# A change to a kernel

A Trainium2 kernel in Tile for eight cores. Each change is traced through the code before it is run; then its result is given, and at the end why.

## The inputs

From the reference program:

~~~python
kernel_name = 'mk_metaformer_d1_conv_nchw384_0df0a3'
~~~

The reference program's inputs, by name, type and shape, before any split over the cores:

~~~text
x: bfloat16 [8, 384, 32, 32]
L0_conv_qkv_w: bfloat16 [384, 1152]
L0_conv_qkv_b: bfloat16 [1152]
L0_conv_proj_w: bfloat16 [384, 384]
L0_conv_proj_b: bfloat16 [384]
L0_conv_mlp_w1: bfloat16 [2, 192]
L0_conv_mlp_b1: bfloat16 [192]
L0_conv_mlp_w2: bfloat16 [192, 8]
L0_conv_mlp_b2: bfloat16 [8]
L0_ffn_W1: bfloat16 [1536, 384]
L0_ffn_b1: bfloat16 [1536]
L0_ffn_W2: bfloat16 [384, 1536]
L0_ffn_b2: bfloat16 [384]
~~~

## The kernel

This version passes the check below.

~~~python
from contextlib import ExitStack
import ml_dtypes
import numpy as np
import concourse.bass as bass
from concourse import mybir
from concourse.libnrt import PhysicalAddress, get_dma_mask_from_physical, logical_to_physical_core_id
F = mybir.dt.float32
B = mybir.dt.bfloat16
ACT = mybir.ActivationFunctionType
ALU = mybir.AluOpType
AX = mybir.AxisListType
ET = mybir.EngineType
LIM = 127.99999
SC = 48.0 ** -0.5
def input_shard_spec():
    return {"x": (("core_a", "core_b", "hbm"), None, None, None)}
def fl(ap):
    return ap.rearrange("p a b -> p (a b)")
def _consts():
    u, cc = np.meshgrid(31.0 - np.arange(63), 31.0 - np.arange(64), indexing="ij")
    rel = np.stack([u.reshape(-1), cc.reshape(-1), np.full(4032, 31.0)]).astype(ml_dtypes.bfloat16)
    return rel
def kernel(tc, ins, outs):
    nc = tc.nc
    x = ins["x"]
    qkv_w, qkv_b = ins["L0_conv_qkv_w"], ins["L0_conv_qkv_b"]
    proj_w, proj_b = ins["L0_conv_proj_w"], ins["L0_conv_proj_b"]
    mw1, mb1, mw2 = ins["L0_conv_mlp_w1"], ins["L0_conv_mlp_b1"], ins["L0_conv_mlp_w2"]
    W1, b1, W2, b2 = ins["L0_ffn_W1"], ins["L0_ffn_b1"], ins["L0_ffn_W2"], ins["L0_ffn_b2"]
    egrid = nc.dram_tensor("egrid", [8, 4032], B)
    reld = nc.inline_tensor(_consts(), "reltab")
    idd = nc.inline_tensor(np.eye(128, dtype=np.float32), "ident")
    idbd = nc.inline_tensor(np.eye(128).astype(ml_dtypes.bfloat16), "identb")
    pid = nc.sync.partition_id()
    with tc.sbuf_pool(name="c", bufs=1) as c, tc.sbuf_pool(name="w", bufs=2) as w, \
            tc.psum_pool(name="s", bufs=3) as psS, tc.psum_pool(name="pv", bufs=1) as psV, \
            tc.psum_pool(name="mi", bufs=1) as psM, ExitStack() as st:
        early = st.enter_context(ExitStack())
        ep = early.enter_context(tc.sbuf_pool(name="early", bufs=1))
        ms = st.enter_context(tc.manual_schedule(
            engines={ET.PE, ET.Activation, ET.DVE, ET.Pool, ET.SP}))
        ones = c.tile([128, 128], B, name="ones")
        nc.vector.memset(ones[:], 1.0)
        warm = c.tile([128, 512], B, name="warm")
        nc.vector.memset(warm[:], 1.0)
        rel = ep.tile([128, 4032], B, name="rel")
        w1s = c.tile([128, 192], B, name="w1s")
        for g in range(2):
            nc.sync.dma_start(out=w1s[32 * g:32 * g + 2], in_=mw1[:, :])
            nc.sync.dma_start(out=w1s[32 * g + 2:32 * g + 3], in_=mb1[:].unsqueeze(0))
            nc.gpsimd.dma_start(out=rel[32 * g:32 * g + 3], in_=reld[:, :])
        xt = c.tile([128, 3, 1024], B, name="xt")
        xv = x[0].rearrange("(k p) h w -> p k (h w)", p=128)
        for n in range(2):
            nc.scalar.dma_start(out=xt[:, :, n * 512:(n + 1) * 512], in_=xv[:, :, n * 512:(n + 1) * 512])
        nc.scalar.preload_act_table_set("gelu_and_others")
        idb = c.tile([128, 128], B, name="idb")
        nc.sync.dma_start(out=idb[:], in_=idbd[:, :])
        w2b = c.tile([128, 3, 8], B, name="w2b")
        nc.vector.memset(w2b[:], 0.0)
        wraw = c.tile([128, 3, 1152], B, name="wraw")
        nc.sync.dma_start(out=wraw[:], in_=qkv_w[:, :].rearrange("(k p) n -> p k n", p=128))
        nc.sync.dma_start(out=w2b[:, 0], in_=mw2[0:128, :])
        nc.sync.dma_start(out=w2b[0:64, 1], in_=mw2[128:192, :])
        nc.sync.dma_start(out=w2b[64:128, 2], in_=mw2[128:192, :])
        bqb = c.tile([128, 8], B, name="bqb")
        nc.vector.memset(bqb[:], 0.0)
        for hh in range(2):
            nc.sync.dma_start(
                out=bqb[hh * 64:hh * 64 + 48, 0:4],
                in_=qkv_b[0:384].rearrange("(j e d) -> e d j", e=2, d=48)[hh])
        idf = c.tile([128, 128], F, name="idf")
        nc.sync.dma_start(out=idf[:], in_=idd[:, :])
        w1t = c.tile([128, 3, 1536], B, name="w1t")
        nc.sync.dma_start_transpose(out=w1t[:], in_=W1[:, :])
        w2t = c.tile([128, 12, 384], B, name="w2t")
        nc.sync.dma_start_transpose(out=w2t[:], in_=W2[:, :])
        for hh in range(2):
            nc.sync.dma_start(
                out=bqb[hh * 64:hh * 64 + 48, 4:8],
                in_=qkv_b[768:1152].rearrange("(j e d) -> e d j", e=2, d=48)[hh])
        small = c.tile([128, 18], B, name="small")
        nc.sync.dma_start(out=small[:, 0:3], in_=proj_b[:].rearrange("(k p) -> p k", p=128))
        nc.sync.dma_start(out=small[:, 3:6], in_=b2[:].rearrange("(k p) -> p k", p=128))
        nc.sync.dma_start(out=small[:, 6:18], in_=b1[:].rearrange("(k p) -> p k", p=128))
        onesf = c.tile([1, 128], F, name="onesf")
        nc.vector.memset(onesf[:], 1.0)
        mhalf = c.tile([128, 4], F, name="mhalf")
        nc.vector.memset(mhalf[:], -0.5)
        w2f = c.tile([128, 3, 32], F, name="w2f")
        nc.vector.memset(w2f[:], 0.0)
        qT = [c.tile([128, 1024], B, name=f"qT{j}") for j in range(4)]
        kT = [c.tile([128, 1024], B, name=f"kT{j}") for j in range(4)]
        vs = [c.tile([128, 8, 2, 64], B, name=f"vs{j}") for j in range(4)]
        wqk = [c.tile([128, 3, 2, 2, 64], B, name=f"wqk{j}") for j in range(4)]
        for j in range(4):
            nc.vector.memset(wqk[j][:, :, :, :, 48:64], 0.0)
            nc.vector.memset(vs[j][:, :, :, 48:64], 1.0)
        wp = c.tile([128, 4, 384], B, name="wp")
        nc.gpsimd.memset(wp[:], 0.0)
        xn = c.tile([128, 3, 1024], B, name="xn", tag="xn")
        hidA = ep.tile([128, 4, 1008], F, name="hidA")
        hidB = ep.tile([128, 2, 1008], F, name="hidB")
        def warmup(ap, n):
            for _ in range(n):
                nc.tensor.matmul(ap, lhsT=ones[:], rhs=warm[:], start=True, stop=True)
        def relmm(i, pre):
            ps = psS.tile([128, 2, 512], F, name="ps", tag="s")
            warmup(ps[:, 0], pre)
            for e in range(1 if i < 4 else 2):
                for m in range(2):
                    g = slice(32 * m, 32 * m + 3)
                    if i < 4:
                        o = i * 1008 + m * 504
                        nc.tensor.matmul(ps[:, m, 0:504], lhsT=w1s[g, 0:128], rhs=rel[g, o:o + 504],
                                         start=True, stop=True)
                    else:
                        o = (2 * e + i - 4) * 1008 + m * 504
                        nc.tensor.matmul(ps[64 * e:64 * e + 64, m, 0:504], lhsT=w1s[g, 128:192],
                                         rhs=rel[g, o:o + 504], start=True, stop=True, skip_group_check=True)
            dst = hidA[:, i] if i < 4 else hidB[:, i - 4]
            nc.scalar.activation(dst.rearrange("p (m f) -> p m f", m=2), ps[:, :, 0:504], ACT.Gelu, scale=1.0 / 31.0)
        gp = []
        def gridmm(kc):
            for m in range(2):
                for q in range(4):
                    hid = hidA[:, q] if kc == 0 else hidB[:, q % 2]
                    nc.tensor.matmul(gp[m][32 * q:32 * q + 32, 0:504], lhsT=w2f[:, 0 if kc == 0 else 1 + q // 2],
                                     rhs=hid[:, m * 504:m * 504 + 504],
                                     start=(kc == 0), stop=(kc == 1), skip_group_check=True)
        def ln_sq(src, n):
            sq = w.tile([128, 3, 512], B, name="sq", tag="sq")
            sl = slice(n * 512, (n + 1) * 512)
            nc.vector.tensor_tensor(sq[:], src[:, :, sl], src[:, :, sl], op=ALU.mult)
            return sq
        def ln_sum(src, n, sq, pool, tag):
            ps = pool.tile([128, 512], F, name="lns", tag=tag)
            for i in range(4):
                for k in range(3):
                    o = n * 512 + i * 128
                    nc.tensor.matmul(ps[:, i:i + 1], lhsT=src[:, k, o:o + 128], rhs=ones[:, 0:1],
                                     start=(k == 0), stop=(k == 2), skip_group_check=True)
            for i in range(4):
                for k in range(3):
                    nc.tensor.matmul(ps[:, 4 + i:5 + i], lhsT=sq[:, k, i * 128:(i + 1) * 128], rhs=ones[:, 0:1],
                                     start=(k == 0), stop=(k == 2), skip_group_check=True)
            return ps
        def ln_small(ps, eps):
            s8 = w.tile([128, 8], F, name="s8", tag="s8")
            nc.vector.tensor_scalar(s8[:], ps[:, 0:8], 1.0 / 384.0, None, op0=ALU.mult)
            hl = w.tile([128, 12], B, name="hl", tag="hl")
            nc.vector.tensor_copy(hl[:, 0:4], s8[:, 0:4])
            nc.vector.tensor_tensor(hl[:, 4:8], s8[:, 0:4], hl[:, 0:4], op=ALU.subtract)
            m2 = w.tile([128, 4], F, name="m2", tag="m2")
            nc.vector.tensor_tensor(m2[:], s8[:, 0:4], s8[:, 0:4], op=ALU.mult)
            var = w.tile([128, 4], F, name="var", tag="var")
            nc.vector.tensor_tensor(var[:], s8[:, 4:8], m2[:], op=ALU.subtract)
            nc.vector.tensor_scalar(var[:], var[:], 0.0, eps, op0=ALU.max, op1=ALU.add)
            nc.gpsimd.tensor_tensor(hl[:, 8:12], var[:], mhalf[:], op=ALU.pow)
            return hl
        def bcol(ap):
            return ap.broadcast_to([128, 128])
        def ln_bm(hl, mb):
            for i in range(4):
                o = mb[:, i * 128:(i + 1) * 128]
                nc.tensor.matmul(o, lhsT=bcol(hl[:, i:i + 1]), rhs=idb[:], start=True, stop=False, skip_group_check=True)
                nc.tensor.matmul(o, lhsT=bcol(hl[:, 4 + i:5 + i]), rhs=idb[:], start=False, stop=True, skip_group_check=True)
        def ln_br(hl, rb):
            for i in range(4):
                nc.tensor.matmul(rb[:, i * 128:(i + 1) * 128], lhsT=bcol(hl[:, 8 + i:9 + i]), rhs=idb[:],
                                 start=True, stop=True, skip_group_check=True)
        def ln_d(src, n, mb):
            d = w.tile([128, 3, 512], B, name="d", tag="d")
            nc.vector.tensor_tensor(d[:], src[:, :, n * 512:(n + 1) * 512], mb.unsqueeze(1).broadcast_to([128, 3, 512]),
                                    op=ALU.subtract)
            return d
        def ln_r(rb, act):
            rs = w.tile([128, 512], B, name="rs", tag="rs")
            if act:
                nc.scalar.activation(rs[:], rb, ACT.Copy)
            else:
                nc.vector.tensor_copy(rs[:], rb)
            return rs
        def ln_m(dst, n, d, rs):
            nc.vector.tensor_tensor(dst[:, :, n * 512:(n + 1) * 512], d[:], rs[:].unsqueeze(1).broadcast_to([128, 3, 512]),
                                    op=ALU.mult)
        def wpad(j):
            for t in range(2):
                nc.gpsimd.tensor_copy(wqk[j][:, :, t, :, 0:48],
                                      wraw[:, :, t * 384 + j * 96:t * 384 + j * 96 + 96].rearrange("p k (e d) -> p k e d", e=2))
        def rev(n):
            hi = 1023 - n * 512
            lo = hi - 512
            return slice(hi, lo if lo >= 0 else None, -1)
        def qk_mm(j, t, n, ps):
            for k in range(3):
                nc.tensor.matmul(ps, lhsT=fl(wqk[j][:, k, t]), rhs=xn[:, k, n * 512:(n + 1) * 512],
                                 start=(k == 0), stop=(k == 2))
        wps = psM.tile([128, 512], F, name="wps", tag="mi")
        warmup(wps[:], 8)
        bqf = c.tile([128, 4], F, name="bqf")
        sq0 = ln_sq(xt, 0)
        sq1 = ln_sq(xt, 1)
        relmm(0, 0)
        relmm(1, 2)
        relmm(2, 2)
        st0 = ln_sum(xt, 0, sq0, psM, "mi")
        hl0 = ln_small(st0, 1e-6)
        relmm(3, 2)
        st1 = ln_sum(xt, 1, sq1, psV, "pv")
        hl1 = ln_small(st1, 1e-6)
        mb0 = psS.tile([128, 2, 512], F, name="mb0", tag="s")
        warmup(mb0[:, 0], 2)
        ln_bm(hl0, mb0[:, 0])
        d0 = ln_d(xt, 0, mb0[:, 0])
        relmm(4, 2)
        relmm(5, 2)
        wpad(0)
        ln_br(hl0, mb0[:, 1])
        rs0 = ln_r(mb0[:, 1], False)
        ln_m(xn, 0, d0, rs0)
        nc.vector.tensor_copy(w2f[:, :, 0:8], w2b[:])
        nc.vector.tensor_copy(bqf[:], bqb[:, 0:4])
        gp.append(psV.tile([128, 512], F, name="gp0", tag="pv"))
        gp.append(psM.tile([128, 512], F, name="gp1", tag="mi"))
        warmup(gp[1][:], 3)
        gridmm(0)
        nc.scalar.preload_act_table_set("natural_log_exp_and_others")
        kq0 = psS.tile([128, 2, 512], F, name="kq0", tag="s")
        warmup(kq0[:, 0], 1)
        qk_mm(0, 1, 0, kq0[:, 0])
        qk_mm(0, 0, 0, kq0[:, 1])
        nc.scalar.activation(kT[0][:, 0:512], kq0[:, 0], ACT.Copy)
        nc.scalar.activation(qT[0][:, rev(0)], kq0[:, 1], ACT.Identity, bias=bqf[:, 0:1])
        gridmm(1)
        gm = c.tile([128, 2], F, name="gm")
        for m in range(2):
            nc.vector.tensor_reduce(gm[:, m:m + 1], gp[m][:, 0:504], AX.X, ALU.max)
        nc.vector.tensor_tensor(gm[:, 0:1], gm[:, 0:1], gm[:, 1:2], op=ALU.max)
        for j in range(1, 4):
            wpad(j)
        smf = c.tile([128, 18], F, name="smf")
        pbf, b2f, b1f = smf[:, 0:3], smf[:, 3:6], smf[:, 6:18]
        for hh in range(2):
            nc.sync.dma_start(
                out=wp[hh * 64:hh * 64 + 48],
                in_=proj_w[:, :].rearrange("(j e d) n -> e d j n", e=2, d=48)[hh])
        early.close()
        att = st.enter_context(ExitStack())
        ptp = att.enter_context(tc.sbuf_pool(name="pt", bufs=20, reuse_waits="tile"))
        ea = att.enter_context(tc.sbuf_pool(name="ea", bufs=1, reuse_waits="tile"))
        E = [ea.tile([128, 2, 63, 32], B, name=f"E{j}") for j in range(4)]
        gr = c.tile([1, 32], F, name="gr")
        gr4 = c.tile([1, 4, 32], F, name="gr4")
        nbias = c.tile([128, 1], F, name="nbias")
        eg = c.tile([128, 2, 504], B, name="eg")
        def gmax():
            tp = psS.tile([128, 2, 512], F, name="tp", tag="s")
            nc.tensor.transpose(tp[0:1, 0, 0:128], gm[:, 0:1], idf[:])
            nc.vector.tensor_reduce(gr[:], tp[0:1, 0, 0:128].rearrange("p (q h) -> p h q", q=4), AX.X, ALU.max)
            nc.vector.tensor_copy(gr4[:], gr[:].unsqueeze(1).broadcast_to([1, 4, 32]))
            nc.tensor.matmul(tp[:, 1, 0:1], lhsT=fl(gr4[:]), rhs=onesf[0:1, 0:1], start=True, stop=True)
            nc.vector.tensor_scalar(nbias[:], tp[:, 1, 0:1], -1.0, 66.0, op0=ALU.mult, op1=ALU.add)
            mb1 = psS.tile([128, 2, 512], F, name="mb1", tag="s")
            ln_bm(hl1, mb1[:, 0])
            ln_br(hl1, mb1[:, 1])
            d1 = ln_d(xt, 1, mb1[:, 0])
            rs1 = ln_r(mb1[:, 1], False)
            ln_m(xn, 1, d1, rs1)
        def egrid_exp():
            for m in range(2):
                nc.scalar.activation(eg[:, m], gp[m][:, 0:504], ACT.Exp, bias=nbias[:, 0:1])
            for q in range(4):
                (nc.sync if q % 2 else nc.scalar).dma_start(out=egrid[:, q * 1008:(q + 1) * 1008],
                                                            in_=fl(eg[32 * q:32 * q + 8]))
            for lo, hi in ((16, 32), (32, 60), (0, 16)):
                for e in range(2):
                    for a in range(4):
                        (nc.scalar if lo == 16 and e else nc.sync).dma_start(
                            out=E[0][32 * a:32 * a + 32, e, lo:hi],
                            in_=bass.AP(tensor=egrid, offset=e * 4032 + (a + lo) * 64,
                                        ap=[[1, 32], [64, hi - lo], [1, 32]]))
            for j in range(1, 4):
                for a in range(4):
                    nc.sync.dma_start(
                        out=E[j][32 * a:32 * a + 32].rearrange("p e r w -> p (e r) w")[:, 0:123],
                        in_=bass.AP(tensor=egrid, offset=2 * j * 4032 + a * 64, ap=[[1, 32], [64, 123], [1, 32]]))
        def kq1():
            ps = psS.tile([128, 2, 512], F, name="kq1", tag="s")
            qk_mm(0, 1, 1, ps[:, 0])
            qk_mm(0, 0, 1, ps[:, 1])
            nc.vector.tensor_copy(kT[0][:, 512:1024], ps[:, 0])
            nc.vector.tensor_scalar(qT[0][:, rev(1)], ps[:, 1], bqf[:, 0:1], None, op0=ALU.add)
        def mi_tile(pv):
            if pv:
                return psV.tile([128, 512], F, name="mip", tag="pv")
            return psM.tile([128, 512], F, name="mim", tag="mi")
        def q_proj(j, n, pv=False):
            ps = mi_tile(pv)
            qk_mm(j, 0, n, ps[:])
            return lambda: nc.vector.tensor_scalar(qT[j][:, rev(n)], ps[:], bqf[:, j:j + 1], None, op0=ALU.add)
        def k_proj(j, n, pv=False):
            ps = mi_tile(pv)
            qk_mm(j, 1, n, ps[:])
            return lambda: nc.vector.tensor_copy(kT[j][:, n * 512:(n + 1) * 512], ps[:])
        def v_proj(j, n, pv=False):
            ps = mi_tile(pv)
            for i in range(4):
                kt = 4 * n + i
                for k in range(3):
                    nc.tensor.matmul(ps[:, i * 96:(i + 1) * 96], lhsT=xn[:, k, kt * 128:(kt + 1) * 128],
                                     rhs=wraw[:, k, 768 + j * 96:864 + j * 96], start=(k == 0), stop=(k == 2),
                                     skip_group_check=True)
            return lambda: nc.vector.tensor_copy(vs[j][:, 4 * n:4 * n + 4, :, 0:48],
                                                 ps[:, 0:384].rearrange("p (t e d) -> p t e d", t=4, e=2))
        oT = [c.tile([128, 1024], B, name=f"oT{j}") for j in range(4)]
        def norm_a(j, n, pv):
            ou = w.tile([128, 512], B, name="ou", tag="ou")
            nc.vector.tensor_copy(ou[:], pv[:])
            return ou
        def norm_b(ou):
            lp = psV.tile([128, 512], F, name="lp", tag="pv")
            for q in range(4):
                nc.tensor.matmul(lp[:, 2 * q:2 * q + 2], lhsT=ou[:, q * 128:(q + 1) * 128], rhs=sel[:],
                                 start=True, stop=True, skip_group_check=True)
            return lp
        def norm_c(lp):
            lr = w.tile([128, 8], F, name="lr", tag="lr")
            nc.vector.reciprocal(lr[:], lp[:, 0:8])
            lb = w.tile([128, 8], B, name="lb", tag="lb")
            nc.vector.tensor_copy(lb[:], lr[:])
            return lb
        def norm_d(lb):
            rb = psV.tile([128, 512], F, name="rb", tag="pv")
            for q in range(4):
                for hh in range(2):
                    nc.tensor.matmul(rb[64 * hh:64 * hh + 64, q * 128:(q + 1) * 128],
                                     lhsT=lb[:, 2 * q + hh:2 * q + hh + 1].broadcast_to([128, 64]), rhs=idb[:],
                                     start=True, stop=True, skip_group_check=True)
            return rb
        def norm_e(j, n, rb, ou):
            nc.vector.tensor_tensor(oT[j][:, rev(1 - n)], rb[:], ou[:], op=ALU.mult)
        nm1 = c.tile([128, 5], F, name="nm1")
        nm2 = c.tile([128, 5], F, name="nm2")
        def bin_mean1(g, pv=False):
            ps = mi_tile(pv)
            for k in range(3):
                nc.tensor.matmul(ps[:, 0:307], lhsT=ones[:], rhs=w1t[:, k, g * 307:(g + 1) * 307], start=(k == 0), stop=(k == 2))
            return lambda: nc.vector.tensor_reduce(nm1[:, g:g + 1], ps[:, 0:307], AX.X, ALU.add)
        def bin_mean2(pv=False):
            ps = mi_tile(pv)
            for k in range(12):
                nc.tensor.matmul(ps[:, 0:380], lhsT=ones[:], rhs=w2t[:, k, 0:380], start=(k == 0), stop=(k == 11))
            return lambda: nc.vector.tensor_reduce(nm2[:, 0:5], ps[:, 0:380].rearrange("p (g f) -> p g f", g=5), AX.X, ALU.add)
        def bin_scale(nm, cnt):
            nc.vector.tensor_scalar(nm[:], nm[:], 1.0 / cnt, None, op0=ALU.mult)
        def bin_apply(wt, g, gs, nm):
            v = wt[:, :, g * gs:(g + 1) * gs]
            nc.vector.tensor_scalar(v, v, nm[:, g:g + 1], 1e30, op0=ALU.subtract, op1=ALU.mult)
            nc.vector.tensor_scalar(v, v, 1.0, -1.0, op0=ALU.min, op1=ALU.max)
        def vbias(pv=False):
            ps = mi_tile(pv)
            for m in range(3):
                for j in range(4):
                    nc.tensor.matmul(ps[:, m:m + 1], lhsT=wp[:, j, m * 128:(m + 1) * 128], rhs=bqb[:, 4 + j:5 + j],
                                     start=(j == 0), stop=(j == 3), skip_group_check=True)
            def ev():
                nc.vector.tensor_copy(smf[:], small[:])
                nc.vector.tensor_tensor(pbf, pbf, ps[:, 0:3], op=ALU.add)
            return ev
        t = c.tile([128, 3, 1024], B, name="t")
        tn = c.tile([128, 3, 1024], B, name="tn", tag="xn")
        def proj(n, m):
            ps = psS.tile([128, 512], F, name="psp", tag="s")
            sl = slice(n * 512, (n + 1) * 512)
            if n == 0:
                warmup(ps[:], 2)
            nc.tensor.matmul(ps[:], lhsT=idb[:], rhs=xt[:, m, sl], start=True, stop=False)
            for j in range(4):
                nc.tensor.matmul(ps[:], lhsT=wp[:, j, m * 128:(m + 1) * 128], rhs=oT[j][:, sl],
                                 start=False, stop=(j == 3))
            nc.scalar.activation(t[:, m, sl], ps[:], ACT.Identity, bias=pbf[:, m:m + 1])
        l2 = {}
        def ln2_a(n):
            sl = slice(n * 512, (n + 1) * 512)
            sq = w.tile([128, 3, 512], B, name="sq", tag="sq")
            nc.scalar.activation(sq[:], t[:, :, sl], ACT.Square)
            st_ = ln_sum(t, n, sq, psM, "mi")
            l2[n] = ln_small(st_, 1e-5)
        def ln2_b(n):
            mb = psS.tile([128, 2, 512], F, name="mb2", tag="s")
            ln_bm(l2[n], mb[:, 0])
            ln_br(l2[n], mb[:, 1])
            d = ln_d(t, n, mb[:, 0])
            rs = ln_r(mb[:, 1], True)
            ln_m(tn, n, d, rs)
        units = [(j, n, kt) for j in range(4) for n in range(2) for kt in range(8)]
        N = len(units)
        C = N // 2
        fill, dve = {}, {}
        def at(step, f, *a):
            fill.setdefault(step, []).append((f, a))
        def dv(step, f, *a):
            dve.setdefault(step, []).append((f, a))
        at(1, v_proj, 0, 0)
        at(1, v_proj, 0, 1, True)
        at(2, q_proj, 1, 0)
        at(2, k_proj, 1, 0, True)
        at(3, k_proj, 1, 1)
        at(3, q_proj, 1, 1, True)
        at(4, v_proj, 1, 0)
        at(4, v_proj, 1, 1, True)
        for g, cc_ in enumerate((5, 6, 7, 14, 15)):
            at(cc_, bin_mean1, g)
        at(7, bin_mean2)
        dv(9, bin_scale, nm2, 76.0 * 1536.0)
        dv(17, bin_scale, nm1, 307.0 * 384.0)
        for j in (2, 3):
            b0 = 8 * (j - 1)
            for i, (f, n) in enumerate(((q_proj, 0), (k_proj, 0), (k_proj, 1), (v_proj, 0), (v_proj, 1), (q_proj, 1))):
                at(b0 + i, f, j, n)
        at(22, vbias)
        for g in range(5):
            dv((10, 12, 14, 15, 18)[g], bin_apply, w2t, g, 76, nm2)
            dv((20, 22, 23, 24, 25)[g], bin_apply, w1t, g, 307, nm1)
        stile, ptile, pvt = {}, {}, {}
        def qk(i):
            j, n, kt = units[i]
            s = psS.tile([128, 2, 512], F, name="s", tag="s")
            qo = 512 * (1 - n)
            for hh in range(2):
                r = slice(64 * hh, 64 * hh + 64)
                nc.tensor.matmul(s[:, hh], lhsT=kT[j][r, kt * 128:(kt + 1) * 128], rhs=qT[j][r, qo:qo + 512],
                                 start=True, stop=True)
            stile[i] = s
        def soft(i):
            p = ptp.tile([128, 2, 512], B, name="p")
            nc.scalar.activation(p[:], stile.pop(i)[:], ACT.Exp, scale=SC)
            ptile[i] = p
        def mult(i):
            j, n, kt = units[i]
            p = ptile[i]
            ro = 4 * kt + 16 * (1 - n)
            ew = E[j][:, :, ro:ro + 16].rearrange("p e a b -> p e (a b)")
            (nc.gpsimd if i % 8 in (0, 2, 5) else nc.vector).tensor_tensor(p[:], p[:], ew, op=ALU.mult)
        def pvm(i):
            j, n, kt = units[i]
            if kt == 0:
                pvt[j, n] = psV.tile([128, 512], F, name="pv", tag="pv")
            pv = pvt[j, n]
            p = ptile.pop(i)
            for hh in range(2):
                nc.tensor.matmul(pv[64 * hh:64 * hh + 64, :], lhsT=vs[j][:, kt, hh], rhs=p[:, hh],
                                 start=(kt == 0), stop=(kt == 7), skip_group_check=True)
        qk(0)
        qk(1)
        gmax()
        nc.vector.memset(w1t[:, :, 1535:1536], 0.0)
        nc.vector.memset(w2t[:, :, 380:384], 0.0)
        sel = c.tile([128, 2], B, name="sel")
        nc.vector.tensor_copy(sel[:, 0:1], idf[:, 48:49])
        nc.vector.tensor_copy(sel[:, 1:2], idf[:, 112:113])
        MS = 5
        evs, nstate = [], None
        nmul = npv = 0
        mulcy = {}
        cy = 0
        while npv < N - 4 or nstate:
            if cy < C:
                soft(2 * cy)
                soft(2 * cy + 1)
                if cy == 0:
                    kq1()
                    egrid_exp()
                if cy + 1 < C:
                    qk(2 * cy + 2)
                    qk(2 * cy + 3)
            for f in evs:
                f()
            evs = []
            for f, a in dve.pop(cy, []):
                f(*a)
            todo = []
            if cy >= MS:
                cap = min(N, 2 * cy)
                todo = list(range(nmul, min(cap, nmul + 4)))
            step = nstate[0] if nstate else 0
            if step == 1:
                nstate[3] = norm_a(nstate[1], nstate[2], pvt.pop((nstate[1], nstate[2])))
            elif step == 2:
                lb = norm_c(nstate[4])
                rb = norm_d(lb)
            for i in todo[:1]:
                mult(i)
                mulcy[i] = cy
            if step == 2:
                norm_e(nstate[1], nstate[2], rb, nstate[3])
            for i in todo[1:]:
                mult(i)
                mulcy[i] = cy
            nmul += len(todo)
            fs = fill.pop(cy, [])
            for f, a in fs:
                evs.append(f(*a))
            if step == 1:
                nstate[4] = norm_b(nstate[3])
                nstate[0] = 2
            else:
                done = None
                if step == 2:
                    done = nstate
                    nstate = None
                if npv < N and npv + 3 in mulcy and mulcy[npv + 3] < cy + (1 if cy >= C else 0):
                    for i in range(npv, npv + 4):
                        pvm(i)
                    npv += 4
                    j, n, kt = units[npv - 1]
                    if kt == 7:
                        nstate = [1, j, n, None, None]
            cy += 1
        for i in range(nmul, N):
            mult(i)
        for i in range(npv, N):
            pvm(i)
        ou = norm_a(3, 1, pvt.pop((3, 1)))
        lp = norm_b(ou)
        lb = norm_c(lp)
        proj(0, 0)
        rb = norm_d(lb)
        norm_e(3, 1, rb, ou)
        proj(0, 1)
        proj(0, 2)
        for m in range(3):
            proj(1, m)
            if m == 0:
                ln2_a(0)
        ln2_b(0)
        ln2_a(1)
        att.close()
        lt = st.enter_context(tc.sbuf_pool(name="late", bufs=1, reuse_waits="tile"))
        def gscale(mx, mult, tag):
            mx1 = c.tile([128, 1], F, name="mx1" + tag)
            nc.vector.tensor_reduce(mx1[:], mx[:], AX.X, ALU.max)
            tp = psS.tile([128, 512], F, name="tpg", tag="s")
            nc.tensor.transpose(tp[0:1, 0:128], mx1[:], idf[:])
            g = c.tile([1, 4], F, name="g" + tag)
            nc.vector.tensor_reduce(g[:, 0:1], tp[0:1, 0:128], AX.X, ALU.max)
            nc.vector.tensor_scalar(g[:, 1:2], g[:, 0:1], 1e-5, 1.0 / 128.0, op0=ALU.add, op1=ALU.mult)
            nc.vector.reciprocal(g[:, 2:3], g[:, 1:2])
            gb = psS.tile([128, 512], F, name="gb", tag="s")
            nc.tensor.matmul(gb[:, 0:1], lhsT=onesf[0:1, :], rhs=g[:, 2:3], start=True, stop=True)
            s = c.tile([128, 1], F, name="s" + tag)
            if mult is None:
                nc.vector.tensor_copy(s[:], gb[:, 0:1])
            else:
                nc.vector.tensor_tensor(s[:], gb[:, 0:1], mult[:], op=ALU.mult)
            return s
        y = lt.tile([128, 12, 1024], B, name="y")
        mx = c.tile([128, 24], F, name="mx")
        def ffn1(n, m, i):
            pool, tag = ((psS, "s"), (psS, "s"), (psS, "s"), (psV, "pv"))[i % 4]
            sl = slice(n * 512, (n + 1) * 512)
            ps = pool.tile([128, 512], F, name="psf", tag=tag)
            for k in range(3):
                nc.tensor.matmul(ps[:], lhsT=w1t[:, k, m * 128:(m + 1) * 128], rhs=tn[:, k, sl],
                                 start=(k == 0), stop=(k == 2))
            nc.scalar.activation(y[:, m, sl], ps[:], ACT.Identity, bias=b1f[:, m:m + 1])
            nc.vector.tensor_reduce(mx[:, 12 * n + m:12 * n + m + 1], y[:, m, sl], AX.X, ALU.max, apply_absolute_value=True)
        for m in range(2):
            ffn1(0, m, m)
        ln2_b(1)
        ev57 = lt.tile([128, 3, 3072], B, name="ev57")
        def sends(cc, items):
            for arm in tc.SwitchCoreId([ET.Pool], n=512):
                r = arm.logical % 8
                def phys(q):
                    return logical_to_physical_core_id(arm.logical - r + q, arm.node_id_4, trn_type="TRN2")
                dst = phys(0)
                pa = PhysicalAddress.from_phys(dst)
                total = {}
                if all(q != r for q, *_ in items):
                    cc.wait_entry_barrier(synchronizes=[items[0][1]])
                for q, d_ap, s_ap, k in items:
                    mask = get_dma_mask_from_physical(phys(q), dst)
                    total.setdefault(k, [0, []])
                    total[k][0] += bin(mask).count("1")
                    total[k][1].append(d_ap)
                    if q == r:
                        cc.remote_dma(d_ap, s_ap, remote_sem=cc.sems[k], pid=pa.pnc, routing_id=pa.rid,
                                      dma_engine_mask=mask)
                if r == 0:
                    for k, (n, aps) in total.items():
                        cc.wait_inc(cc.sems[k], n, acquire=aps)
        ev = [lt.tile([128, 5, 512], B, name=f"ev{i}") for i in range(6)]
        cc = st.enter_context(tc.collective(replica_groups=[list(range(8))],
                                            shared_outs=[ev57[:]] + [e[:] for e in ev], sems=7))
        sends(cc, [(5 + r, ev57[:, r], fl(t[:]), 6) for r in range(3)])
        for k in tc.Switch({ET.SP: pid}, 8):
            if k == 0:
                for r in range(3):
                    nc.sync.dma_start(out=outs[0][5 + r].rearrange("(k p) h w -> p k (h w)", p=128),
                                      in_=ev57[:, r].rearrange("p (k f) -> p k f", k=3))
        for i in range(2, 24):
            ffn1(i // 12, i % 12, i)
        nc.scalar.preload_act_table_set("gelu_and_others")
        s1 = gscale(mx, None, "1")
        accs = [psS.tile([128, 2, 512], F, name=f"acc{o}", tag="s") for o in range(2)]
        acc = [accs[0][:, 0], accs[0][:, 1], accs[1][:, 0], accs[1][:, 1],
               psV.tile([128, 512], F, name="acc2", tag="pv")[:], psM.tile([128, 512], F, name="acc3", tag="mi")[:]]
        warmup(acc[4], 6)
        warmup(acc[5], 6)
        def ffn2(m, o, n):
            nc.tensor.matmul(acc[2 * o + n], lhsT=w2t[:, m, o * 128:(o + 1) * 128], rhs=y[:, m, n * 512:(n + 1) * 512],
                             start=(m == 0), stop=(m == 11))
        for m in range(12):
            nc.scalar.activation(y[:, m], y[:, m], ACT.Gelu, scale=s1[:, 0:1])
            nc.vector.tensor_scalar(y[:, m], y[:, m], LIM, None, op0=ALU.min)
            if m < 6:
                for o in range(3):
                    for n in range(2):
                        ffn2(m, o, n)
        pieces = [(o, n) for o in range(3) for n in range(2)]
        z = [lt.tile([128, 512], F, name=f"z{i}") for i in range(6)]
        ob = [lt.tile([128, 512], B, name=f"ob{i}") for i in range(6)]
        mz = c.tile([128, 6], F, name="mz")
        def zev(i):
            nc.scalar.activation(z[i][:], acc[i], ACT.Identity, bias=b2f[:, i // 2:i // 2 + 1])
            nc.vector.tensor_reduce(mz[:, i:i + 1], z[i][:], AX.X, ALU.max, apply_absolute_value=True)
        for i, (o, n) in enumerate(pieces):
            for m in range(6, 12):
                ffn2(m, o, n)
            if i in (1, 3):
                zev(i - 1)
            if i in (1, 3, 4, 5):
                zev(i)
        s2 = gscale(mz, None, "2")
        for i, (o, n) in enumerate(pieces):
            nc.vector.tensor_scalar(z[i][:], z[i][:], s2[:, 0:1], LIM, op0=ALU.mult, op1=ALU.min)
            nc.vector.scalar_tensor_tensor(ob[i][:], in0=z[i][:], scalar=-LIM, in1=t[:, o, n * 512:(n + 1) * 512],
                                           op0=ALU.max, op1=ALU.add)
        for grp in ((0, 1), (2, 3), (4, 5)):
            sends(cc, [(r, ev[i][:, r], ob[i][:], i) for i in grp for r in range(5)])
        for k in tc.Switch({ET.SP: pid}, 8):
            if k == 0:
                for i, (o, n) in enumerate(pieces):
                    nc.sync.dma_start(
                        out=outs[0][0:5, o * 128:(o + 1) * 128].rearrange(
                            "r p h w -> p r (h w)")[:, :, n * 512:(n + 1) * 512],
                        in_=ev[i][:])
~~~

## The check

Each version is built for the chip and then run in the instruction-level simulator with its race detector on. The run must end, and the outputs must be finite and agree with the reference within bounds. A version can fail by a data race, a semaphore race, a deadlock, NaN or inf, wrong values, a read of memory that it has not written, or a refusal by the build. The simulator fills memory that was never written with NaN and refuses most reads of bytes that still belong to an earlier tile. Tile gives a tile its slot at its first write; tiles of one tag take their slots in the order in which the code first writes them, while other ready work may be reordered; a deadlock over slots is found when the kernel is built. The race detector takes semaphore waits and drains, with what follows from them, as order. Queue order serves between TensorE's matmuls and transposes, except in the row-tile case below; on another engine it does not order a compute instruction's write after an earlier compute instruction's read, whatever the distance. It also counts as data races, when nothing orders them, two engines on one PSUM bank and 32-partition quadrant, reads included; two matmuls from different row tiles of one tiling mode into one bank and quadrant; and two Pool instructions in which different Q7 cores both read or both write the same 16 partitions, the cores being counted from each operand's start partition. A wait on an engine's compute instruction covers its earlier compute instructions. Most reads of SBUF or PSUM bytes last written under another tensor's name are refused, padding included.

## Change 1, to the kernel above

~~~diff
--- before.py
+++ after.py
@@ -11,6 +11,7 @@
 AX = mybir.AxisListType
 ET = mybir.EngineType
 LIM = 127.99999
+SHIFT = 60.0
 SC = 48.0 ** -0.5
 def input_shard_spec():
     return {"x": (("core_a", "core_b", "hbm"), None, None, None)}
@@ -28,6 +29,7 @@
     mw1, mb1, mw2 = ins["L0_conv_mlp_w1"], ins["L0_conv_mlp_b1"], ins["L0_conv_mlp_w2"]
     W1, b1, W2, b2 = ins["L0_ffn_W1"], ins["L0_ffn_b1"], ins["L0_ffn_W2"], ins["L0_ffn_b2"]
     egrid = nc.dram_tensor("egrid", [8, 4032], B)
+    bgrid = nc.dram_tensor("bgrid", [8, 4032], F)
     reld = nc.inline_tensor(_consts(), "reltab")
     idd = nc.inline_tensor(np.eye(128, dtype=np.float32), "ident")
     idbd = nc.inline_tensor(np.eye(128).astype(ml_dtypes.bfloat16), "identb")
@@ -251,6 +253,7 @@
         ea = att.enter_context(tc.sbuf_pool(name="ea", bufs=1, reuse_waits="tile"))
         E = [ea.tile([128, 2, 63, 32], B, name=f"E{j}") for j in range(4)]
         gr = c.tile([1, 32], F, name="gr")
+        gz = c.tile([128, 1], F, name="gz")
         gr4 = c.tile([1, 4, 32], F, name="gr4")
         nbias = c.tile([128, 1], F, name="nbias")
         eg = c.tile([128, 2, 504], B, name="eg")
@@ -260,7 +263,8 @@
             nc.vector.tensor_reduce(gr[:], tp[0:1, 0, 0:128].rearrange("p (q h) -> p h q", q=4), AX.X, ALU.max)
             nc.vector.tensor_copy(gr4[:], gr[:].unsqueeze(1).broadcast_to([1, 4, 32]))
             nc.tensor.matmul(tp[:, 1, 0:1], lhsT=fl(gr4[:]), rhs=onesf[0:1, 0:1], start=True, stop=True)
-            nc.vector.tensor_scalar(nbias[:], tp[:, 1, 0:1], -1.0, 66.0, op0=ALU.mult, op1=ALU.add)
+            nc.vector.tensor_scalar(nbias[:], tp[:, 1, 0:1], -1.0, SHIFT, op0=ALU.mult, op1=ALU.add)
+            nc.vector.tensor_copy(gz[:], gp[1][:, 503:504])
             mb1 = psS.tile([128, 2, 512], F, name="mb1", tag="s")
             ln_bm(hl1, mb1[:, 0])
             ln_br(hl1, mb1[:, 1])
@@ -340,6 +344,49 @@
             return rb
         def norm_e(j, n, rb, ou):
             nc.vector.tensor_tensor(oT[j][:, rev(1 - n)], rb[:], ou[:], op=ALU.mult)
+        nq = c.tile([128, 4, 2], F, name="nq")
+        nqf = c.tile([128, 2], F, name="nqf")
+        chk = c.tile([1, 8], F, name="chk")
+        flag = c.tile([1, 1], mybir.dt.int32, name="flag")
+        def norms_sq(j):
+            sqs = []
+            for i, src in enumerate((qT[j], kT[j])):
+                sq = w.tile([128, 1024], B, name=f"nsq{i}", tag=f"nsq{i}")
+                nc.vector.tensor_tensor(sq[:], src[:], src[:], op=ALU.mult)
+                sqs.append(sq)
+            nsq[j] = sqs
+        def norms_mm(j, pv=False):
+            ps = mi_tile(pv)
+            for i, sq in enumerate(nsq.pop(j)):
+                for b in range(8):
+                    o = 16 * i + 2 * b
+                    nc.tensor.matmul(ps[:, o:o + 2], lhsT=sq[:, b * 128:(b + 1) * 128], rhs=hsel[:],
+                                     start=True, stop=True, skip_group_check=True)
+            return lambda: nc.vector.tensor_reduce(nq[:, j], ps[:, 0:32].rearrange("p (i f) -> p i f", i=2), AX.X, ALU.max)
+        nsq = {}
+        def check_a(pv=False):
+            nc.vector.tensor_reduce(nqf[:], nq[:].rearrange("p j i -> p i j"), AX.X, ALU.max)
+            ps = mi_tile(pv)
+            nc.tensor.transpose(ps[0:1, 0:128], nqf[:, 0:1], idf[:])
+            nc.tensor.transpose(ps[0:1, 128:256], nqf[:, 1:2], idf[:])
+            nc.tensor.transpose(ps[0:1, 256:384], gz[:], idf[:])
+            def ev():
+                nc.vector.tensor_reduce(chk[:, 0:2], ps[0:1, 0:256].rearrange("p (i f) -> p i f", i=2), AX.X, ALU.max)
+                dd = c.tile([1, 8], F, name="dd")
+                nc.vector.tensor_tensor(dd[:], gr[:, 0:8], ps[0:1, 288:296], op=ALU.subtract)
+                nc.vector.tensor_reduce(chk[:, 2:3], dd[:], AX.X, ALU.max)
+                nc.vector.tensor_scalar(chk[:, 3:4], chk[:, 0:1], chk[:, 1:2], SC * SC, op0=ALU.mult, op1=ALU.mult)
+                nc.vector.tensor_scalar(chk[:, 2:3], chk[:, 2:3], -1.0, SHIFT + 71.0, op0=ALU.mult, op1=ALU.add)
+                nc.vector.tensor_scalar(chk[:, 2:3], chk[:, 2:3], 0.0, None, op0=ALU.max)
+                nc.vector.tensor_tensor(chk[:, 4:5], chk[:, 2:3], chk[:, 2:3], op=ALU.mult)
+                nc.vector.tensor_scalar(chk[:, 5:6], chk[:, 3:4], 4.0, chk[:, 4:5], op0=ALU.mult, op1=ALU.subtract)
+                nc.vector.tensor_scalar(chk[:, 6:7], chk[:, 3:4], -400.0, chk[:, 5:6], op0=ALU.add, op1=ALU.max)
+                nc.vector.tensor_scalar(chk[:, 7:8], chk[:, 6:7], 0.0, None, op0=ALU.is_gt)
+                nc.vector.tensor_copy(flag[:], chk[:, 7:8])
+            return ev
+        def check_load():
+            flagv.append(nc.values_load(flag[:], engines=(ET.PE, ET.Activation, ET.DVE, ET.Pool, ET.SP), min_val=0, max_val=1))
+        flagv = []
         nm1 = c.tile([128, 5], F, name="nm1")
         nm2 = c.tile([128, 5], F, name="nm2")
         def bin_mean1(g, pv=False):
@@ -394,6 +441,65 @@
             d = ln_d(t, n, mb[:, 0])
             rs = ln_r(mb[:, 1], True)
             ln_m(tn, n, d, rs)
+        def exact_attention():
+            with tc.sbuf_pool(name="xa", bufs=1) as xa, tc.sbuf_pool(name="xw", bufs=2) as xw:
+                relx = xa.tile([128, 4032], B, name="relx")
+                hA = xa.tile([128, 1008], F, name="hA")
+                bgs = xa.tile([128, 2, 504], F, name="bgs")
+                gx = [psV.tile([128, 512], F, name="gx0", tag="pv"), psM.tile([128, 512], F, name="gx1", tag="mi")]
+                nc.sync.dma_start(out=relx[0:3], in_=reld[:, :])
+                for q in range(4):
+                    for half in range(2):
+                        ch = 128 if half == 0 else 64
+                        ps = psS.tile([128, 2, 512], F, name="psx", tag="s")
+                        for m in range(2):
+                            o = q * 1008 + m * 504
+                            nc.tensor.matmul(ps[0:ch, m, 0:504], lhsT=w1s[0:3, half * 128:half * 128 + ch],
+                                             rhs=relx[0:3, o:o + 504], start=True, stop=True)
+                        nc.scalar.activation(hA[0:ch].rearrange("p (m f) -> p m f", m=2), ps[0:ch, :, 0:504], ACT.Gelu,
+                                             scale=1.0 / 31.0)
+                        for m in range(2):
+                            nc.tensor.matmul(gx[m][32 * q:32 * q + 32, 0:504], lhsT=w2f[0:ch, half],
+                                             rhs=hA[0:ch, m * 504:m * 504 + 504], start=(half == 0), stop=(half == 1),
+                                             skip_group_check=True)
+                for m in range(2):
+                    nc.vector.tensor_copy(bgs[:, m], gx[m][:, 0:504])
+                for q in range(4):
+                    nc.sync.dma_start(out=bgrid[:, q * 1008:(q + 1) * 1008], in_=fl(bgs[32 * q:32 * q + 8]))
+                nc.scalar.preload_act_table_set("natural_log_exp_and_others")
+                for h in range(8):
+                    j, hh = h // 2, h % 2
+                    r = slice(64 * hh, 64 * hh + 64)
+                    bw = xw.tile([128, 60, 32], F, name="bw")
+                    for a in range(4):
+                        nc.sync.dma_start(out=bw[32 * a:32 * a + 32],
+                                          in_=bass.AP(tensor=bgrid, offset=h * 4032 + a * 64, ap=[[1, 32], [64, 60], [1, 32]]))
+                    for qb in range(8):
+                        ps = psS.tile([128, 2, 512], F, name="psx", tag="s")
+                        for m in range(2):
+                            nc.tensor.matmul(ps[:, m], lhsT=qT[j][r, qb * 128:(qb + 1) * 128],
+                                             rhs=kT[j][r, m * 512:(m + 1) * 512], start=True, stop=True)
+                        sb = xw.tile([128, 1024], F, name="sb")
+                        nc.vector.scalar_tensor_tensor(sb[:], in0=fl(ps[:]), scalar=SC, in1=fl(bw[:, 4 * qb:4 * qb + 32]),
+                                                       op0=ALU.mult, op1=ALU.add)
+                        st_ = xw.tile([128, 4], F, name="st")
+                        nc.vector.tensor_reduce(st_[:, 0:1], sb[:], AX.X, ALU.max)
+                        nc.vector.tensor_scalar(st_[:, 1:2], st_[:, 0:1], -1.0, None, op0=ALU.mult)
+                        pe_ = xw.tile([128, 1024], F, name="pe")
+                        nc.scalar.activation(pe_[:], sb[:], ACT.Exp, bias=st_[:, 1:2])
+                        nc.vector.tensor_reduce(st_[:, 2:3], pe_[:], AX.X, ALU.add)
+                        nc.vector.reciprocal(st_[:, 3:4], st_[:, 2:3])
+                        nc.vector.tensor_scalar(pe_[:], pe_[:], st_[:, 3:4], None, op0=ALU.mult)
+                        pt_ = psS.tile([128, 2, 512], F, name="ptx", tag="s")
+                        for kt in range(8):
+                            nc.tensor.transpose(fl(pt_[:])[:, kt * 128:(kt + 1) * 128], pe_[:, kt * 128:(kt + 1) * 128], idf[:])
+                        pb = xw.tile([128, 8, 128], B, name="pb")
+                        nc.scalar.activation(pb[:].rearrange("p a b -> p (a b)"), fl(pt_[:]), ACT.Copy)
+                        po = psV.tile([128, 512], F, name="pox", tag="pv")
+                        for kt in range(8):
+                            nc.tensor.matmul(po[r, 0:128], lhsT=vs[j][:, kt, hh], rhs=pb[:, kt], start=(kt == 0), stop=(kt == 7))
+                        hi = 1023 - 128 * qb
+                        nc.vector.tensor_copy(oT[j][r, hi:(hi - 128 if hi >= 128 else None):-1], po[r, 0:128])
         units = [(j, n, kt) for j in range(4) for n in range(2) for kt in range(8)]
         N = len(units)
         C = N // 2
@@ -420,6 +526,11 @@
             for i, (f, n) in enumerate(((q_proj, 0), (k_proj, 0), (k_proj, 1), (v_proj, 0), (v_proj, 1), (q_proj, 1))):
                 at(b0 + i, f, j, n)
         at(22, vbias)
+        for j, (c0, c1) in enumerate(((8, 23), (11, 24), (24, 25), (25, 26))):
+            dv(c0, norms_sq, j)
+            at(c1, norms_mm, j)
+        at(28, check_a)
+        dv(30, check_load)
         for g in range(5):
             dv((10, 12, 14, 15, 18)[g], bin_apply, w2t, g, 76, nm2)
             dv((20, 22, 23, 24, 25)[g], bin_apply, w1t, g, 307, nm1)
@@ -457,6 +568,10 @@
         gmax()
         nc.vector.memset(w1t[:, :, 1535:1536], 0.0)
         nc.vector.memset(w2t[:, :, 380:384], 0.0)
+        hsel = c.tile([128, 2], B, name="hsel")
+        nc.vector.memset(hsel[:], 0.0)
+        nc.vector.memset(hsel[0:64, 0:1], 1.0)
+        nc.vector.memset(hsel[64:128, 1:2], 1.0)
         sel = c.tile([128, 2], B, name="sel")
         nc.vector.tensor_copy(sel[:, 0:1], idf[:, 48:49])
         nc.vector.tensor_copy(sel[:, 1:2], idf[:, 112:113])
@@ -525,9 +640,12 @@
         ou = norm_a(3, 1, pvt.pop((3, 1)))
         lp = norm_b(ou)
         lb = norm_c(lp)
-        proj(0, 0)
         rb = norm_d(lb)
         norm_e(3, 1, rb, ou)
+        att.close()
+        with tc.If(flagv[0] > 0):
+            exact_attention()
+        proj(0, 0)
         proj(0, 1)
         proj(0, 2)
         for m in range(3):
@@ -536,7 +654,6 @@
                 ln2_a(0)
         ln2_b(0)
         ln2_a(1)
-        att.close()
         lt = st.enter_context(tc.sbuf_pool(name="late", bufs=1, reuse_waits="tile"))
         def gscale(mx, mult, tag):
             mx1 = c.tile([128, 1], F, name="mx1" + tag)
~~~

### Trace

1. Hunks in order.
 - `SHIFT = 60.0`: replaces 66.0 in `nbias`.
 - `bgrid`: new DRAM tensor [8, 4032] F.
 - `gz` [128,1]: a DVE copy of `gp[1][:, 503:504]` (PSUM, tag "mi") in `gmax`.
 - `nq`, `nqf`, `chk`, `flag`, `dd`; `norms_sq`, `norms_mm`, `check_a`, `check_load`: tags nsq0/nsq1 in `w`, PSUM tag "mi".
 - `exact_attention`: pools `xa`, `xw`; PSUM tags "s", "pv", "mi"; rewrites `oT`.
 - Schedule entries: dv 8, 11, 24, 25, 30; at 23, 24, 25, 26, 28.
 - `hsel` [128,2].
 - Tail: `proj(0, 0)` moves behind `norm_e`; `att.close()` moves up; `tc.If(flagv[0] > 0)` is added.

2. `SHIFT`. E is exp(b − max + 60), and the softmax divides by the ones column, so a common factor cancels. The largest exponent falls from 66 to 60, which leaves more headroom. The small end loses e^6. Could a row underflow? Its diagonal bias would have to lie near 147 below the maximum, less the score. `check_a` tests that very gap, so values hold on the unflagged path.

3. `gz`. `gridmm` writes `gp[m][32q:32q+32, 0:504]` for all four q, so column 503 is written on all 128 partitions. ACT reads this tile only in `egrid_exp`, called after `gmax`; Tile orders the two engines on the bank. The next "mi" tile comes from fill step 1. Which offset is it? For q=1, m=1 the index is 1008+504+503 = 2015 = 31·64+31, the (0,0) offset, on partitions 32..39. The transpose puts them at 256+32 = 288, which is `ps[0:1, 288:296]`. Correct.

4. `norms_sq` slots, bufs=2 per tag. j=0 at dv 8 and j=1 at dv 11 take both slots. `norms_mm(0)` is at fill 23. j=2 at dv 24 needs j=0's slot, whose reader was issued in cycle 23. `norms_mm(1)` is at fill 24, then j=3 at dv 25 takes j=1's slot. `norms_mm(2)` is at 25 and `norms_mm(3)` at 26. No reader comes after the writer that needs its slot, so no cycle arises.

5. Are qT and kT complete then? Pair 0: `kq1` in cycle 0. Pair 1: fills 2 and 3, evicted by 4. Pair 2: fills 8..13, last eviction 14. Pair 3: fills 16..21, last eviction 22, before dv 25. Rows 48:64 are zero through `wqk` padding and `bqb` zeros, and they are written. The `hsel` memsets cover the whole tile before the loop.

6. `norms_mm`: o = 16i+2b runs 0, 2, … 30, giving 32 columns, each start=True and never accumulated, so cleared bits do no harm. The reduce reads 0:32 as [128,2,16] into `nq[:, j]`. Steps 23 to 26 and 28 each hold one "mi" tile, evicted next cycle; 22 is `vbias`. Clean.

7. `check_a` at 28: `nq` is finished by the eviction in 27. Transposes write row 0, columns 0:384, and its `ev` in 29 reads 0:256 and 288:296. `dd` has one PSUM input, which the Trainium skill permits (of two, the second would read as zeros). Pointer scalars are F like their neighbours. `chk` columns: 0:2, then 2 (from `dd`), 3, 4, 5, 6, 7, each written before read. `flag` is written in cycle 29.

8. `check_load` at dv 30. With N=64 and C=32 the loop goes beyond 30, so `flagv` is filled. Five engines wait on the DVE copy into `flag`. Could that lock? The copy depends on PE transposes from cycle 28, which precede PE's own load in cycle 30. No cycle. `min_val=0, max_val=1` agrees with the is_gt result.

9. `exact_attention` shapes. The relx matmul has K=3, M=128 or 64, 504 columns. `w2f[0:ch, half]`: half 0 holds w2 rows 0..127, half 1 rows 128..191 on partitions 0..63. First trip q=0 writes gx rows 0..31, last q=3 rows 96..127; each group starts at half 0 and adds at half 1, in its own quadrant. The K=128 and K=64 matmuls both sit at row 0, so they are not different row tiles of one mode. `bgs` copies 0:504, all written.

10. Bias window: `bw[32a+b, r, w]` is bgrid[(a+r)·64 + b + w]. The last element is 62·64+62 = 4030, below 4032. With r = 4qb+ky this equals reversed query row plus key row, the same index as E's. `4 * qb + 32` ends at 60 for qb=7. qT is stored reversed, so column 128qb+i is query 1023−128qb−i. The oT slice starts at 1023 for qb=0, 255 down to 128 for qb=6, and 127 with None for qb=7. Every oT column is rewritten.

11. Banks: psx and ptx are two banks each in a three-slot tag; gx0 and pox share "pv", and the `bgs` copy reads gx0 before pox is first written. QK on rows 0..63 and 64..127 (different row tiles) falls in different h, with DVE reads between uses of a bank. Every compute output goes to PSUM from PE and out through DVE or ACT; DMA never touches PSUM. Clean.

12. Space at the late stage, in bytes. `c`: weights, identities, xt and small tiles through wp 68800, xn 6144, bqf, gm and smf 160, gr to eg 2720, oT 8192, nq to dd 160, nm 64, t 6144, hsel and sel 64, mx, gscale tiles and mz 320: 92768. `w`: 16832 plus 8192 for nsq, 25024. late: y 24576, ev57 18432, ev 30720, z 12288, ob 6144: 92160. The sum is 209952. The Trainium skill's SBUF page gives about 208 KiB usable, 212992. It fits by about 2,900. The att stage adds 40960+32256 to `c` and `w` and stays near 191000; xa+xw add 52032. Both are smaller.

13. Tail. `att.close()` follows the last `mult`, `pvm` and `norm_e`, so nothing reads pt or E after it. xa and xw open on those bytes and close before `lt`. `proj(0, 0)` reads oT[0..3] after the If, so a rewritten oT is what it sees. Could late tiles skip the wait on pt when the If is not taken? The printed lines leave that to Tile, which generates every semaphore; no line defeats it. Act tables: the branch reloads `natural_log_exp_and_others` before Exp, and the later code needs only Identity, Copy and Square until its gelu preload.

14. Weighing. Both outcomes of the flag lead to a valid softmax. No unwritten read, slot cycle or bank clash was found. The riskiest new access is late's reuse of bytes behind a conditional pool, covered by Tile's dependency tracking, followed by the margin of about 2,900 bytes. The forecast is that it passes, with some doubt over the five-engine If.

Verdict before the run: it passes the check (chance of passing: 69 in 100).

### Result

The version passed the check.

## Why change 1 passed

A near version read memory that it had not written, or went out of bounds:

~~~text
concourse.bass_interp.WorkerFailure: Worker process crashed during simulation: 1 (exit code 1), 2 (exit code 1), 3 (exit code 1), 4 (exit code 1), 5 (exit code 1), 6 (exit code 1), 7 (exit code 1), 8 (exit code 1)
Worker 1 raised RuntimeError: Attempt to read data for sbuf tensor nq_405 (id: 70) accessed memory that's partially uninitialized
(The other workers' errors are in this exception's `raised`, and on stderr.)
~~~

From that version to this one:

~~~diff
--- before.py
+++ after.py
@@ -527,9 +527,9 @@
                 at(b0 + i, f, j, n)
         at(22, vbias)
-        for j, cy_ in enumerate((6, 7, 16, 25)):
-            dv(cy_, norms_sq, j)
-            at(cy_ + (3 if j == 0 else 2), norms_mm, j)
-        at(27, check_a)
-        dv(29, check_load)
+        for j, (c0, c1) in enumerate(((8, 23), (11, 24), (24, 25), (25, 26))):
+            dv(c0, norms_sq, j)
+            at(c1, norms_mm, j)
+        at(28, check_a)
+        dv(30, check_load)
         for g in range(5):
             dv((10, 12, 14, 15, 18)[g], bin_apply, w2t, g, 76, nm2)
~~~

The place most easily broken is the read of `nq` in `check_a`. The code decides it: `norms_mm` only issues matmuls at its step and returns the lambda that writes `nq[:, j]`. The loop appends that lambda to `evs` and runs it one cycle later. `check_a`, by contrast, executes `nc.vector.tensor_reduce(nqf[:], nq[:]...` at once, within the fill step itself. So it must sit at least one cycle after the last `norms_mm`.

Here `(25, 26)` puts `norms_mm` for j=3 in cycle 26. Its eviction runs in cycle 27, after that cycle's `soft` and `qk` calls and before its fill steps, and `at(28, check_a)` reads all four columns afterwards. The eviction of `check_a` then writes `flag` in cycle 29, ahead of `dv(30, check_load)`.

The near version had `(6, 7, 16, 25)` with two cycles added for j=3, so `norms_mm(3)` fell at 27, the same step as `at(27, check_a)`. The eviction that writes `nq[:, 3]` was issued only in cycle 28, after the reduce. Columns 0 to 2 were already written, which matches "nq_405 ... partially uninitialized". The message names the tensor but not the reading instruction; the reduce in `check_a` is the only printed reader of `nq`.

The flagged branch `exact_attention` may not have been taken in this run; nothing printed tells.

On a chip. No chip run of this version is shown, and a pass in the simulator leaves that open.

The trace in hindsight. The forecast was right. Step 7 decided it, with "`nq` is finished by the eviction in 27" against a read at 28; step 6 supports it with "evicted next cycle". 

Recounted: `c` 92768, `w` 25024 (`hl` takes 64 bytes) and late 92160 give 209952 bytes, about 2,900 below the limit of about 212,800; the diagonal index 2015 lands at column 288.

Step 13 rested on Tile's handling of a conditional pool, and step 8 on the five-engine load; the pass settles both for the build and for this run's path. It does not show whether `exact_attention` gives right values.

To carry over. When a helper returns a deferred write that the loop runs one cycle later, check that any step which reads the result at once is scheduled at least one cycle after the last such helper, not in the same step.
